# Selective state-space scan over level embeddings, then top-2 mixture-of-experts FFN

A Trainium2 kernel in raw Bass, and a series of changes to it. Each change is traced through the code, then its result is given.

The kernel runs in two phases on hand-placed semaphores. In the first, 4096 tokens pass in 8 chunks of 512 and 32 channel groups: the Tensor engine expands table rows by one-hot matmuls, the Scalar engine copies the decays out of PSUM, the Vector engine scans, and the Pool engine shares the products with C. The end-of-chunk work of the previous chunk (projection, layer norms, transposes, router logits, routing) is woven into fixed groups of the current one, the later routing steps into those of the next, with `pre` as a two-bank PSUM buffer and `rows4` as its SBUF partner. Routed rows are scattered to `rows_dram` by expert. In the second phase every engine walks tiles of 256 rows through three rotating slots, and Pool adds the gated expert outputs into `out`.

## The inputs

The reference program's inputs, by name, type and shape:

~~~text
x: int32 [32, 128]
L0_tok_level_emb: float32 [32, 256]
L0_attn_w_in: float32 [512, 256]
L0_attn_b_in: float32 [512]
L0_attn_w_dt: float32 [256, 256]
L0_attn_b_dt: float32 [256]
L0_attn_A_log: float32 [256, 16]
L0_attn_w_B: float32 [16, 256]
L0_attn_b_B: float32 [16]
L0_attn_w_C: float32 [16, 256]
L0_attn_b_C: float32 [16]
L0_attn_D: float32 [256]
L0_attn_w_out: float32 [256, 256]
L0_attn_b_out: float32 [256]
L0_attn_gamma: float32 [256]
L0_attn_beta: float32 [256]
L0_ffn_router_w: float32 [8, 256]
L0_ffn_w1: float32 [8, 256, 1024]
L0_ffn_w2: float32 [8, 1024, 256]
~~~

## The kernel

This version passes the check below. Parts that the changes do not touch are left out, as marked.

~~~python
import concourse.bass as bass
from concourse import mybir
from contextlib import ExitStack
BATCH, SEQ = 32, 128
NTOK = BATCH * SEQ
LEVELS = 32
HID = 256
STATE = 16
FFN = 1024
EXPERTS = 8
TOPK = 2
CAP = max(1, int(1.25 * NTOK / EXPERTS * TOPK))
TOK_SCALE = 0.15
EPS = 1e-5
P = 128
GCH = P // STATE
GROUPS = HID // GCH
CHUNK = 512
NCHUNK = NTOK // CHUNK
TILES = CHUNK // P
COPIES = 3 * LEVELS
TT = 256
REGION = TOPK * CAP
DUMMY_ROW = EXPERTS * REGION
FTILES = (TOPK * NTOK + EXPERTS * (TT - 1)) // TT
NROWS = DUMMY_ROW + TT
XW = HID + EXPERTS + 1
INIT_PARTS = 9
DROP = 1.0e6
X_UP = 16.0
W_UP = 64.0
H_UP = 16.0
def channel_order():
    order = []
    for half in range(2):
        for row in range(P):
            strip, block, e = row // 32, (row % 32) // GCH, row % GCH
            order.append(half * P + (4 * block + strip) * GCH + e)
    return order
def program(nc, x_tok, level_emb, w_inT, b_in, w_dtT, b_dt, a_log, w_BT, b_B, w_CT, b_C, d_skip,
            w_outT, b_out, gamma, beta, router_wT, w1, w2, out):
    f32, bf16, f16, i32 = mybir.dt.float32, mybir.dt.bfloat16, mybir.dt.float16, mybir.dt.int32
    ALU, ACT, AX = mybir.AluOpType, mybir.ActivationFunctionType, mybir.AxisListType
    ctx = ExitStack()
    with ctx:
        def sb(name, shape, dt=f32):
            return ctx.enter_context(nc.sbuf_tensor(name, shape, dt))
        def ps(name, shape, dt=f32):
            return ctx.enter_context(nc.psum_tensor(name, shape, dt))
        def sem(name):
            return ctx.enter_context(nc.semaphore(name))
        level_dram = nc.dram_tensor("level_scratch", [BATCH, SEQ], f32, kind="Internal").ap()
        rows_dram = nc.dram_tensor("dispatch_rows", [NROWS, XW], f32, kind="Internal").ap()
        WSEC = 2 * FFN
        weights = sb("weights", [P, EXPERTS * 4 * WSEC], f16)
        W1H, W1L, W2H, W2L = range(4)
        def wsec(e, which, at, n):
            return weights[:, bass.ds((e * 4 + which) * WSEC + at, n)]
        scratch = weights[:, 4 * 4 * WSEC:].bitcast(f32)
        T_N = HID * STATE
# ... lines 61 to 67 left out
        def part(phase, n, dt=f32):
            words = n if dt in (f32, i32) else n // 2
            at = used[phase]
            used[phase] += words
            assert used[phase] <= arena_n
            a = arena[:, at:at + words]
            return a if dt == f32 else a.bitcast(dt)
        TA, TB, TC, TZ, TDX, TRB, THB = 0, T_N, 2 * T_N, 2 * T_N + P, 2 * T_N + P + HID, 2 * T_N + P + 2 * HID, 2 * T_N + P + 3 * HID
        NTAB = 2 * T_N + P + 4 * HID
        SMALL = NTAB - TC
        table = part(0, NTAB, bf16)[0:COPIES, :]
        onehot = part(0, NTOK, bf16)[0:COPIES, :]
        HRING, ARING = 16, 4
# ... lines 81 to 85 left out
        PIECE = FFN // 2
        PIECES = 8
        stage = part(0, 2 * PIECE)
        FR = 3
# ... lines 90 to 95 left out
        def hslot(q):
            half, k = divmod(q % HRING, HRING // 2)
            return h_ring[half][:, k * CHUNK:(k + 1) * CHUNK]
        def aslot(q):
            return a_all[:, (q % ARING) * CHUNK:(q % ARING + 1) * CHUNK]
# ... lines 101 to 125 left out
        def tmp(parts, *dims):
            n = 1
            for d in dims:
                n *= d
            at = pro_at[0]
            pro_at[0] += n
            assert pro_at[0] <= 2 * WSEC
            return pro[0:parts, at:at + n]
# ... lines 134 to 139 left out
        NP = HID + 2 * STATE
# ... lines 141 to 157 left out
        NE = EXPERTS
# ... lines 159 to 168 left out
        kept = sb("kept", [P, TILES, 2, NE])
        slot = sb("slot", [P, TILES, NE])
        mul1 = sb("mul1", [P, TILES, 2, NE])
        mul2 = sb("mul2", [P, TILES, 2, NE])
        red1 = sb("red1", [P, TILES, 2])
        red2 = sb("red2", [P, TILES, 2])
        drop = sb("drop", [P, TILES, 2])
        slot_i = sb("slot_i", [P, TILES, 2], i32)
        NT10 = REGION // TT
        FT = FTILES + FR
        thr = sb("thr", [1, NT10])
        tile_no = sb("tile_no", [1, FT])
        one8 = sb("one8", [1, NE])
        stage_at = [0]
        def row(n):
            at = stage_at[0]
            stage_at[0] += n
            assert stage_at[0] <= 2 * PIECE
            return stage[0:1, at:at + n]
        le = row(FT * NE).rearrange("p (i e) -> p i e", e=NE)
        le2 = row(FT * NE).rearrange("p (i e) -> p i e", e=NE)
        gt = row(NE * NT10).rearrange("p (e k) -> p e k", e=NE)
        cnt, n8, nt, ntc = row(2 * NE), row(NE), row(NE), row(NE)
        ex, bel, rw1, rw2 = row(FT), row(FT), row(FT), row(FT)
        tile_expert = sb("tile_expert", [1, FT], i32)
        tile_row = sb("tile_row", [1, FT], i32)
        tile_count = sb("tile_count", [1, 1], i32)
        tgate = [part(1, 2) for k in range(FR)]
        gate = [part(1, 2) for k in range(FR)]
        tok_i = [part(1, 2, i32) for k in range(FR)]
        bank = [ps(f"bank{k}", [P, CHUNK]) for k in range(4)]
        misc = ps("misc", [P, CHUNK])
        xbank, bbank = bank[0:2], bank[2:4] + [misc]
        ybank = ps("ybank", [P, CHUNK])
        pre = ps("pre", [P, TILES * HID])
        logit_ps = pre[:, 0:TILES * NE].rearrange("p (j e) -> p j e", e=NE)
# ... lines 205 to 226 left out
        w_hi, w_lo = sem("w_hi"), sem("w_lo")
        tiles_ready, scan_phase_over = sem("tiles_ready"), sem("scan_phase_over")
        f_in = [sem(f"f_in{k}") for k in range(FR)]
        f_tp, f_xT, f_h, f_g, f_hi, f_lo, f_y, f_tg, f_gate, f_meta, f_ys, f_out = [
            sem(f"f_{k}") for k in ("tp", "xT", "h", "g", "hi", "lo", "y", "tg", "gate", "meta", "ys", "out")]
        XPER = GROUPS + 4
        def xpos(q):
            return q if q < 4 else (q + 2 if q < 18 else q + 3)
        C_POS, Z_POS = 4, (20, 35)
        VEC_MULS = [q for q in range(GROUPS) if q % 4 == 3]
        POOL_MULS = [q for q in range(GROUPS) if q not in VEC_MULS]
        def muls_before(group_list, q):
            return sum(1 for k in group_list if k < q)
        S_GATE, S_STATS1, S_GAMMA, S_H = (21, 5), (10, 11, 12, 12), 13, 17
        S_STATS2, S_NORM2, S_LOW, S_CHOOSE, S_PLACE = 19, 22, 27, 30, 36
        A_STD1, A_STD2, A_NORM2, A_HIGH, A_TURNED = 16, 23, 25, 27, (28, 30)
        T_PROJECT, T_BASE, T_TURN, T_LOGITS, T_COUNT = (7, 9, 10, 11), 17, (27, 29), (29, 31), 36
        P_SEND = 11
        T_SUM = 8
        def piece_slot(k):
            return 2 + 3 * k
        def wait(eng, s, n):
            if not isinstance(n, int) or n > 0:
                eng.wait_ge(s, n)
        def chunks(eng, body):
            body(0, True, False, False)
            body(1, True, True, False)
            with eng.Fori(2, NCHUNK) as c:
                body(c, True, True, True)
            body(NCHUNK, False, True, True)
            body(NCHUNK + 1, False, False, True)
        def tile_steps(eng, step, ahead_=0):
            count = eng.value_load(tile_count[0:1, 0:1], min_val=1, max_val=FTILES)
            def guarded(m, u):
                with eng.If(count > FR * m + u + ahead_):
                    step(m, u)
                eng.end_ifs()
            step(0, 0)
            for u in range(1, FR):
                guarded(0, u)
            with eng.Fori(1, FTILES // FR) as m:
                for u in range(FR):
                    guarded(m, u)
        def ahead(m, u, k):
            return FR * (m + (u + k) // FR) + (u + k) % FR, (u + k) % FR, m + (u + k) // FR
        block = ctx.enter_context(nc.Block())
        @block.sync
        def _(sp_):
            dma = sp_.dma_start
            dma(x_int, x_tok).then_inc(ld_tok, 16)
            for k in range(3):
                dma(emb[k * LEVELS:(k + 1) * LEVELS, :], level_emb).then_inc(ld_emb, 16)
# ... lines 279 to 286 left out
            dma(expA, a_log.rearrange("d n -> (d n)").partition_broadcast(COPIES)).then_inc(ld_a, 16)
            sp_.wait_ge(p_hot, 1)
            dma(level_dram, lev_c).then_inc(lev_out, 16)
            sp_.wait_ge(lev_out, 16)
            dma(lev_all, level_dram.rearrange("b t -> (b t)").partition_broadcast(COPIES)).then_inc(lev_back, 16)
            dma(d_b, d_skip.partition_broadcast(COPIES)).then_inc(ld_d, 16)
# ... lines 293 to 296 left out
            dma(rw[:, :, :], router_wT.rearrange("(c p) n -> p c n", p=P)).then_inc(ld_g, 16)
            sp_.wait_ge(consts2, 1)
            blk = NROWS // TT // INIT_PARTS
            for k in range(INIT_PARTS):
# ... lines 301 to 304 left out
            def load_piece(c, k):
                wait(sp_, w_lo, PIECES * c + k - 1)
                dst = stage[:, (k % 2) * PIECE:(k % 2 + 1) * PIECE]
                if k < 4:
                    src = w1[bass.ds(c, 1), (k // 2) * P:(k // 2 + 1) * P, (k % 2) * PIECE:(k % 2 + 1) * PIECE]
                    dma(dst, src.rearrange("e p n -> p (e n)")).then_inc(w_loaded[k % 2], 16)
                else:
                    src = w2[bass.ds(c, 1), (k - 4) * 2 * P:(k - 3) * 2 * P, :].rearrange("e (j p) n -> p (e j) n", p=P)
                    dma(dst.rearrange("p (j n) -> p j n", j=2), src).then_inc(w_loaded[k % 2], 16)
            def store_h(cp):
                sp_.wait_ge(h_ready, TILES * cp + TILES)
                dma(out[bass.ds(cp * CHUNK, CHUNK), :].rearrange("(j p) n -> p j n", p=P), rows4[:, :, :]).then_inc(h_stored, 16)
            def body(c, main, prev, prev2):
                for q in range(GROUPS):
                    if prev:
                        for k in range(PIECES):
                            if q == max(piece_slot(k - 2), 0):
                                load_piece(c - 1, k)
                        if q == S_H + 1:
                            store_h(c - 1)
            chunks(sp_, body)
            sp_.wait_ge(scattered, 16 * 2 * TILES * NCHUNK)
            sp_.wait_ge(tiles_ready, 1)
            sp_.wait_ge(scan_phase_over, 4)
            def load_x(i, s, first):
                if not first:
                    sp_.wait_ge(f_tp, i - FR + 1)
                    sp_.wait_ge(f_meta, i - FR + 1)
                row = sp_.value_load(tile_row[0:1, bass.ds(i, 1)], min_val=0, max_val=DUMMY_ROW)
                dma(x_in[s], rows_dram[bass.ds(row, TT), :].rearrange("(s p) w -> p s w", p=P)).then_inc(f_in[s], 16)
            for i in range(FR):
                load_x(i, i, True)
            tile_steps(sp_, lambda m, u: load_x(FR * (m + 1) + u, u, False), 1)
        @block.gpsimd
        def _(pool):
            g = nc.gpsimd
            n = [0]
            def link(ins):
                ins.then_inc(consts, 1)
                n[0] += 1
                pool.wait_ge(consts, n[0])
            def diag(t, last=False):
                link(g.memset(t[:, :], 0.0))
                link(g.affine_select(out=t[:, :], in_=t[:, :], compare_op=ALU.not_equal, fill=1.0, base=0,
                                     pattern=[[-1, P]], channel_multiplier=1))
# ... lines 350 to 379 left out
            link(g.iota(init_row[:, :, XW - 1:XW].bitcast(i32), pattern=[[P, 2], [0, 1]], base=NTOK, channel_multiplier=1))
            pool.drain().then_inc(consts2, 1)
            last_row, last_sum = pool.to_reg(DUMMY_ROW - 1), pool.to_reg(NTOK + TT - 1)
            rows_sent, sums_sent = pool.alloc_register("rows_sent"), pool.alloc_register("sums_sent")
            pool.reg_mov(rows_sent, 0)
            pool.reg_mov(sums_sent, 0)
            def mul(c, q):
                pool.wait_ge(scan_done, GROUPS * c + q + 1)
                if q == POOL_MULS[0]:
                    pool.wait_ge(x_copied, XPER * c + C_POS + 2)
                g.tensor_tensor(hslot(q), hslot(q), c_sb, ALU.mult).then_inc(mul_p, 1)
            def send(cp, j, k):
                if j == 0 and k == 0:
                    pool.wait_ge(route_done, cp + 1)
                    pool.reg_add(rows_sent, rows_sent, 16 * TOPK * TILES)
                    pool.wait_ge(rows_init, 16 * (2 * INIT_PARTS + 1))
                g.indirect_dma_start(
                    out=rows_dram, out_offset=bass.IndirectOffsetOnAxis(slot_i[:, j, k:k + 1], 0),
                    in_=payload[:, j, :], in_offset=None, bounds_check=last_row,
                    oob_is_err=False).then_inc(scattered, 16)
            def body(c, main, prev, prev2):
                pairs = [(j, k) for j in range(TILES) for k in range(TOPK)]
                for q in POOL_MULS:
                    if main:
                        mul(c, q)
                    if prev2 and q >= P_SEND and pairs:
                        send(c - 2, *pairs.pop(0))
            chunks(pool, body)
            pool.drain().then_inc(scan_phase_over, 1)
            def step(m, u):
                i, s, _ = ahead(m, u, 0)
                pool.wait_ge(f_ys, i + 1)
                pool.wait_ge(f_meta, i + 1)
                if not isinstance(i, int) or i > 0:
                    pool.wait_ge(f_out, sums_sent)
                pool.reg_add(sums_sent, sums_sent, 32)
                pool.wait_ge(h_stored, 16 * NCHUNK)
                for k in range(2):
                    g.indirect_dma_start(
                        out=out, out_offset=bass.IndirectOffsetOnAxis(tok_i[s][:, k:k + 1], 0),
                        in_=y_sb[s][:, k, :], in_offset=None, compute_op=ALU.add,
                        bounds_check=last_sum, oob_is_err=True).then_inc(f_out, 16)
            pool.wait_ge(tiles_ready, 1)
            tile_steps(pool, step)
            pool.wait_ge(scattered, rows_sent)
            pool.wait_ge(f_out, sums_sent)
        @block.scalar
        def _(act):
            A = nc.scalar.activation
            act.wait_ge(p_var, 1)
            A(nrm[0:COPIES, 1, 0:1], nrm[0:COPIES, 0, 0:1], ACT.Sqrt).then_inc(p_std, 1)
            act.wait_ge(ld_a, 16)
            A(expA, expA, ACT.Exp).then_inc(p_eA, 1)
# ... lines 433 to 436 left out
            def split(k, v, hi):
                act.wait_ge(p_v, k + 1)
                A(hi, v, ACT.Copy).then_inc(p_hi, 1)
                act.wait_ge(p_r, k + 1)
                A(hi, v, ACT.Copy).then_inc(p_mid, 1)
# ... lines 442 to 446 left out
            def copy_decay(c, q):
                act.wait_ge(x_ready, XPER * c + xpos(q) + 1)
                wait(act, scan_done, GROUPS * c + q - (ARING - 1))
                dst = aslot(q).rearrange("p (b t) -> p b t", t=SEQ)[:, :, 1:]
                src = xbank[xpos(q) % 2][:, :].rearrange("p (b t) -> p b t", t=SEQ)[:, :, 1:]
                A(dst, src, ACT.Copy).then_inc(x_copied, 1)
            def copy_c(c):
                wait(act, mul_v, len(VEC_MULS) * c)
                wait(act, mul_p, len(POOL_MULS) * c)
                for k in range(2):
                    act.wait_ge(x_ready, XPER * c + C_POS + k + 1)
                    A(c_sb[:, k * TT:(k + 1) * TT], xbank[(C_POS + k) % 2][:, 0:TT], ACT.Copy).then_inc(x_copied, 1)
            def copy_z(c, half):
                act.wait_ge(x_ready, XPER * c + Z_POS[half] + 1)
                wait(act, v_done, 2 * c + half - 1)
                A(z_sb, xbank[Z_POS[half] % 2][:, :], ACT.Copy).then_inc(x_copied, 1)
            def weight_hi(c, k):
                if isinstance(c, int) and c == NCHUNK - 1 and k == 0:
                    act.wait_ge(sum_done, 8 * NCHUNK)
                act.wait_ge(w_loaded[k % 2], 16 * (PIECES // 2 * c + k // 2 + 1))
                which, at = (W1H, k * PIECE) if k < 4 else (W2H, (k - 4) * PIECE)
                A(wsec(c, which, at, PIECE), stage[:, (k % 2) * PIECE:(k % 2 + 1) * PIECE], ACT.Copy, scale=W_UP).then_inc(w_hi, 1)
            def end_op(cp, q):
# ... lines 470 to 472 left out
                if q == A_STD2:
                    act.wait_ge(var2, cp + 1)
                    A(nrm[:, 1, :], nrm[:, 0, :], ACT.Sqrt).then_inc(std2, 1)
                if q == A_NORM2:
                    act.wait_ge(nrm2, cp + 1)
                    act.wait_ge(h_stored, 16 * (cp + 1))
                if q in (A_NORM2, A_NORM2 + 1):
                    for j in range(2 * (q - A_NORM2), 2 * (q - A_NORM2) + 2):
                        A(rows4[:, j, :], rows4[:, j, :], ACT.Identity, bias=nrm[:, 3, j:j + 1],
                          scale=nrm[:, 2, j:j + 1]).then_inc(x2_ready, 1)
                if q == A_HIGH:
                    act.wait_ge(x2_ready, TILES * cp + TILES)
                    wait(act, scattered, 16 * 2 * TILES * cp)
                    A(x_hi, rows4[:, :, :], ACT.Copy, scale=X_UP).then_inc(hi_ready, 1)
                for k in range(2):
                    if q == A_TURNED[k]:
                        act.wait_ge(xT_ready, 2 * cp + k + 1)
                        wait(act, logit_ready, 2 * cp + k)
                        A(x2T, pre[:, k * CHUNK:(k + 1) * CHUNK].rearrange("p (j c t) -> p j c t", j=2, c=2),
                          ACT.Copy).then_inc(xT_copied, 1)
            def body(c, main, prev, prev2):
                for q in range(GROUPS):
                    if main:
                        copy_decay(c, q)
                        if q == 3:
                            copy_c(c)
                        if q == 17:
                            copy_z(c, 0)
                        if q == 31:
                            copy_z(c, 1)
                    if prev:
                        for k in range(PIECES):
                            if q == piece_slot(k):
                                weight_hi(c - 1, k)
                        end_op(c - 1, q)
            chunks(act, body)
            act.drain().then_inc(scan_phase_over, 1)
            act.wait_ge(scan_phase_over, 4)
            def take_x(i, s, m):
                act.wait_ge(f_in[s], 16 * (m + 1))
                e = act.value_load(tile_expert[0:1, bass.ds(i, 1)], min_val=0, max_val=NE - 1)
                wait(act, f_gate, i - FR + 1)
                A(tgate[s][:, :].unsqueeze(2), x_in[s][:, :, bass.ds(HID + e, 1)], ACT.Tanh, scale=0.5).then_inc(f_tg, 1)
                act.wait_ge(f_tp, i + 1)
                wait(act, f_h, 4 * (i - FR + 1))
                A(x_T[s], xTp16, ACT.Copy).then_inc(f_xT, 1)
            def activate(i, s):
                for b in range(4):
                    act.wait_ge(f_h, 4 * i + b + 1)
                    wait(act, f_lo, 4 * (i - 1) + b + 1)
                    A(g_sb[b], bank[b][:, :], ACT.Gelu, scale=1.0 / (X_UP * W_UP)).then_inc(f_g, 1)
                    act.wait_ge(f_g, 4 * i + b + 1)
                    if b == 0:
                        wait(act, f_y, i - FR + 1)
                    A(h_hi[s][:, 2 * b:2 * b + 2, :], g_sb[b].rearrange("p (j t) -> p j t", j=2), ACT.Copy,
                      scale=H_UP).then_inc(f_hi, 1)
            act.wait_ge(tiles_ready, 1)
            take_x(0, 0, 0)
            activate(0, 0)
            take_x(1, 1, 0)
            def step(m, u):
                i1, s1, _ = ahead(m, u, 1)
                i2, s2, m2 = ahead(m, u, 2)
                activate(i1, s1)
                take_x(i2, s2, m2)
            tile_steps(act, step)
        @block.vector
        def _(dve):
            v = nc.vector
            n = [0]
            base = [0]
            def done(ins):
                ins.then_inc(vstep, 1)
                n[0] += 1
            def after():
                dve.wait_ge(vstep, base[0] + n[0])
            def link(ins):
                done(ins)
                after()
# ... lines 552 to 618 left out
            def parts(k, val, hi, dst):
                dve.wait_ge(p_hi, k + 1)
                v.scalar_tensor_tensor(val, hi, not_first[:, :], val, ALU.mult, ALU.add).then_inc(p_r, 1)
                dve.wait_ge(p_mid, k + 1)
                v.scalar_tensor_tensor(dst, hi, last_copy[:, :], val, ALU.mult, ALU.add).then_inc(p_tab, 1)
# ... lines 624 to 637 left out
            def scan(c, q):
                dve.wait_ge(x_copied, XPER * c + xpos(q) + 1)
                dve.wait_ge(b_ready, GROUPS * c + q + 1)
                if q % 4 == 0:
                    wait(dve, sum_done, 8 * c + q // 4 - HRING // 4 + 1)
                v.tensor_tensor_scan(hslot(q), aslot(q), bbank[q % 3][:, :], 0.0, ALU.mult, ALU.add).then_inc(scan_done, 1)
            def mul(c, q):
                dve.wait_ge(scan_done, GROUPS * c + q + 1)
                dve.wait_ge(x_copied, XPER * c + C_POS + 2)
                v.tensor_tensor(hslot(q), hslot(q), c_sb, ALU.mult).then_inc(mul_v, 1)
            def gate_z(c, half):
                dve.wait_ge(sum_done, 8 * c + 4 * half + 4)
                dve.wait_ge(x_copied, XPER * c + Z_POS[half] + 1)
                wait(dve, pre_ready, 4 * c)
                v.tensor_tensor(v_sb[:, half * CHUNK:(half + 1) * CHUNK], ybank[:, :],
                                z_sb, ALU.mult).then_inc(v_done, 1)
            def weight_lo(c, k):
                dve.wait_ge(w_hi, PIECES * c + k + 1)
                hi, lo, at = (W1H, W1L, k * PIECE) if k < 4 else (W2H, W2L, (k - 4) * PIECE)
                v.scalar_tensor_tensor(wsec(c, lo, at, PIECE), stage[:, (k % 2) * PIECE:(k % 2 + 1) * PIECE], W_UP,
                                       wsec(c, hi, at, PIECE), ALU.mult, ALU.subtract).then_inc(w_lo, 1)
            def stats(src, j):
                done(v.bn_stats(bn6[:, j, :], src))
            def aggregate():
                after()
                done(v.tensor_copy(carried[:, :], bn6[:, 0, 0:1]))
                for j in range(TILES):
                    done(v.bn_aggr(mv[:, j, :], bn6[:, j, :]))
            def variance(ready):
                after()
                v.tensor_scalar(nrm[:, 0, :], mv[:, :, 1], EPS, None, ALU.add).then_inc(ready, 1)
            def end_op(cp, q):
                for j in range(TILES):
                    if q == S_STATS1[j]:
                        dve.wait_ge(pre_ready, TILES * cp + 2 * (j // 2) + 2)
                        stats(pre[:, j * HID:(j + 1) * HID], j)
                if q == S_GAMMA:
                    aggregate()
                if q in (S_GAMMA, S_GAMMA + 1):
                    if q == S_GAMMA:
                        wait(dve, xT_ready, 2 * cp)
                        after()
                    for j in range(2 * (q - S_GAMMA), 2 * (q - S_GAMMA) + 2):
                        v.scalar_tensor_tensor(rows4[:, j, :], pre[:, j * HID:(j + 1) * HID], mv[:, j, 0:1],
                                               gamma_b[:, :], ALU.subtract, ALU.mult).then_inc(t1_ready, 1)
                    if q == S_GAMMA:
                        variance(var1)
                if q == S_H - 1:
                    dve.wait_ge(std1, cp + 1)
                    done(v.reciprocal(nrm[:, 2, :], nrm[:, 1, :]))
                if q in (S_H, S_H + 1):
                    if q == S_H:
                        after()
                        dve.wait_ge(t1_ready, TILES * cp + TILES)
                        dve.wait_ge(hb_ready, cp + 1)
                    for j in range(2 * (q - S_H), 2 * (q - S_H) + 2):
                        v.scalar_tensor_tensor(rows4[:, j, :], rows4[:, j, :], nrm[:, 2, j:j + 1],
                                               pre[:, j * HID:(j + 1) * HID], ALU.mult, ALU.add).then_inc(h_ready, 1)
# ... lines 696 to 751 left out
            CHOOSE_STEPS, PLACE_STEPS = 13, 12
# ... lines 753 to 785 left out
            def routing(cp, q, odd):
                i = 2 * (q - S_CHOOSE) + odd
                if 0 <= i < CHOOSE_STEPS:
                    choose(cp, i)
                i = 2 * (q - S_PLACE) + odd
                if 0 <= i < PLACE_STEPS:
                    place(cp, i)
            def body(c, main, prev, prev2):
                for q in range(GROUPS):
                    if main:
                        scan(c, q)
                    if prev:
                        routing(c - 1, q, 0)
                    if prev2:
                        routing(c - 2, q + GROUPS, 0)
                    if prev and q == 0:
                        mul(c - 1, VEC_MULS[-1])
                    if main:
                        for k in VEC_MULS:
                            if q == max(k, 4) + 1:
                                mul(c, k)
                        if q == S_GATE[0]:
                            gate_z(c, 0)
                    if prev:
                        for k in range(PIECES):
                            if q == piece_slot(k):
                                weight_lo(c - 1, k)
                        if q == S_GATE[1]:
                            gate_z(c - 1, 1)
                        end_op(c - 1, q)
                        routing(c - 1, q, 1)
                    if prev2:
                        routing(c - 2, q + GROUPS, 1)
            LN_STEPS, CHOOSE_COUNT, PLACE_COUNT = TILES + (1 + TILES) + 1, 14, 15
            PER_BODY = 2 * LN_STEPS + CHOOSE_COUNT + PLACE_COUNT
# ... lines 821 to 830 left out
            body(NCHUNK, False, True, True)
            body(NCHUNK + 1, False, False, True)
            link(v.tensor_scalar(cnt[:, :], seen[0:1, TILES, :], float(CAP), None, ALU.min))
            link(v.tensor_tensor(n8[:, :], cnt[:, 0:NE], cnt[:, NE:2 * NE], ALU.add))
            link(v.tensor_tensor(gt[:, :, :], n8[:, :].unsqueeze(2).to_broadcast([1, NE, NT10]),
                                 thr[:, :].unsqueeze(1).to_broadcast([1, NE, NT10]), ALU.is_gt))
            link(v.tensor_reduce(nt[:, :], gt[:, :, :], AX.X, ALU.add))
            link(v.tensor_tensor_scan(ntc[:, :], one8[:, :], nt[:, :], 0.0, ALU.mult, ALU.add))
            link(v.tensor_tensor(le[:, :, :], tile_no[:, :].unsqueeze(2).to_broadcast([1, FT, NE]), ntc[:, :].unsqueeze(1).to_broadcast([1, FT, NE]), ALU.is_ge))
            link(v.tensor_tensor(le2[:, :, :], le[:, :, :], nt[:, :].unsqueeze(1).to_broadcast([1, FT, NE]), ALU.mult))
            link(v.tensor_reduce(ex[:, :], le[:, :, :], AX.X, ALU.add))
            link(v.tensor_reduce(bel[:, :], le2[:, :, :], AX.X, ALU.add))
            link(v.tensor_tensor(rw1[:, :], tile_no[:, :], bel[:, :], ALU.subtract))
            link(v.tensor_scalar(rw2[:, :], ex[:, :], float(REGION), None, ALU.mult))
            link(v.scalar_tensor_tensor(bel[:, :], rw1[:, :], float(TT), rw2[:, :], ALU.mult, ALU.add))
            link(v.tensor_scalar(tile_row[:, :], bel[:, :], float(DUMMY_ROW), None, ALU.min))
            link(v.tensor_copy(tile_count[:, :], ntc[:, NE - 1:NE]))
            v.tensor_scalar(tile_expert[:, :], ex[:, :], float(NE - 1), None, ALU.min).then_inc(tiles_ready, 1)
            dve.drain().then_inc(scan_phase_over, 1)
            dve.wait_ge(scan_phase_over, 4)
            def low_half(i, s):
                for b in range(4):
                    dve.wait_ge(f_hi, 4 * i + b + 1)
                    if b == 0:
                        wait(dve, f_y, i - FR + 1)
                    pair = "p (j t) -> p j t"
                    v.scalar_tensor_tensor(h_lo[s][:, 2 * b:2 * b + 2, :], g_sb[b].rearrange(pair, j=2), H_UP,
                                           h_hi[s][:, 2 * b:2 * b + 2, :], ALU.mult, ALU.subtract).then_inc(f_lo, 1)
            def meta(i, s, m):
                back = 0.5 / (H_UP * W_UP)
                dve.wait_ge(f_tg, i + 1)
                wait(dve, f_ys, i - FR + 1)
                v.tensor_scalar(gate[s][:, :], tgate[s][:, :], back, back, ALU.mult, ALU.add).then_inc(f_gate, 1)
                dve.wait_ge(f_in[s], 16 * (m + 1))
                wait(dve, f_out, 32 * (i - FR + 1))
                v.tensor_copy(tok_i[s][:, :].unsqueeze(2), x_in[s][:, :, XW - 1:XW].bitcast(i32)).then_inc(f_meta, 1)
            def evacuate(i, s):
                dve.wait_ge(f_y, i + 1)
                dve.wait_ge(f_gate, i + 1)
                wait(dve, f_out, 32 * (i - FR + 1))
                last = None
                for k in range(2):
                    last = v.tensor_scalar(y_sb[s][:, k, :], yb[s][:, k * HID:(k + 1) * HID], gate[s][:, k:k + 1], None, ALU.mult)
                last.then_inc(f_ys, 1)
            meta(0, 0, 0)
            low_half(0, 0)
            meta(1, 1, 0)
            def step(m, u):
                i, s, _ = ahead(m, u, 0)
                i1, s1, _ = ahead(m, u, 1)
                i2, s2, m2 = ahead(m, u, 2)
                low_half(i1, s1)
                evacuate(i, s)
                meta(i2, s2, m2)
            tile_steps(dve, step)
        @block.tensor
        def _(pe):
            mm = nc.tensor.matmul
            pe.wait_ge(consts2, 1)
            pe.wait_ge(p_x0, 1)
            for k in range(2):
                last = nc.tensor.transpose(misc[:, k * COPIES:(k + 1) * COPIES], x0[:, k * P:(k + 1) * P], ident[0:COPIES, 0:COPIES])
            last.then_inc(p_x0T, 1)
            pe.wait_ge(p_x0Ts, 1)
# ... lines 895 to 909 left out
            def hot_cols(c, at, n):
                return onehot[:, bass.ds(c * CHUNK + at, n)]
            def expand(c, pos_, lhsT, at=0, n=CHUNK):
                wait(pe, x_copied, XPER * c + pos_ - 1)
                mm(xbank[pos_ % 2][:, 0:n], lhsT, hot_cols(c, at, n), start=True, stop=True).then_inc(x_ready, 1)
            def expand_decay(c, q):
# ... lines 916 to 923 left out
            def expand_input(c, q):
                wait(pe, scan_done, GROUPS * c + (q - 2 if q > 2 else (-1, 0, -2)[q]))
                mm(bbank[q % 3][:, :], table[:, TB + q * P:TB + (q + 1) * P], hot_cols(c, 0, CHUNK),
                   start=True, stop=True).then_inc(b_ready, 1)
            def sum_states(c, b):
                half, blk = b // 4, b % 4
                if blk == 0:
                    wait(pe, v_done, 2 * c + half)
                    mm(ybank[:, :], table[:, TDX + half * P:TDX + (half + 1) * P], hot_cols(c, 0, CHUNK), start=True, stop=False)
                q1 = 4 * b + 4
# ... lines 934 to 938 left out
            def project_out(cp, j):
                if j == 0:
                    pe.wait_ge(v_done, 2 * cp + 2)
                    wait(pe, cnt_taken, cp)
                o = pre[:, j * HID:(j + 1) * HID]
                for half in range(2):
                    at = half * CHUNK + j * P
                    mm(o, v_sb[:, at:at + P], wo[:, half, :], start=(half == 0), stop=False)
                mm(o, hot_cols(cp, j * P, P), table[:, TRB:TRB + HID], start=False, stop=True).then_inc(pre_ready, 1)
            def row_base_terms(cp):
                pe.wait_ge(t1_ready, TILES * cp + TILES)
                for j in range(TILES):
                    last = mm(pre[:, j * HID:(j + 1) * HID], hot_cols(cp, j * P, P), table[:, THB:THB + HID], start=True, stop=True)
                last.then_inc(hb_ready, 1)
            def turn_x2(cp, part_):
                pe.wait_ge(x2_ready, TILES * cp + 2 * part_ + 2)
                for j in (2 * part_, 2 * part_ + 1):
                    for k in range(2):
                        at = j * HID + k * P
                        last = nc.tensor.transpose(pre[:, at:at + P], rows4[:, j, k * P:(k + 1) * P], ident[:, :])
                last.then_inc(xT_ready, 1)
            def logits(cp, part_):
                pe.wait_ge(xT_copied, 2 * cp + part_ + 1)
                for j in range(2):
                    for k in range(2):
                        last = mm(logit_ps[:, 2 * part_ + j, :], x2T[:, j, k, :], rw[:, k, :], start=(k == 0), stop=(k == 1))
                last.then_inc(logit_ready, 1)
            def count_pairs(cp):
                pe.wait_ge(hot_ready, cp + 1)
                oh = hot[:, :, :, :].rearrange("p j k e -> p (j k e)")
                mm(cnt_ps[:, 0, :], tri[:, :], oh, start=True, stop=True)
                mm(cnt_ps[:, 1, :], ones[:, :], oh, start=True, stop=True).then_inc(cnt_ready, 1)
            def body(c, main, prev, prev2):
                for q in range(GROUPS):
                    if main:
                        for k in ((0, 1) if q == 0 else (q + 1,)):
                            if k < GROUPS:
                                expand_decay(c, k)
                        expand_input(c, q)
                        if q >= T_SUM and (q - T_SUM) % 4 == 0:
                            sum_states(c, (q - T_SUM) // 4)
                    if prev:
                        if q < T_SUM and q % 4 == 0:
                            sum_states(c - 1, (q + GROUPS - T_SUM) // 4)
                        for j in range(TILES):
                            if q == T_PROJECT[j]:
                                project_out(c - 1, j)
                        if q == T_BASE:
                            row_base_terms(c - 1)
                        for k in range(2):
                            if q == T_TURN[k]:
                                turn_x2(c - 1, k)
                            if q == T_LOGITS[k]:
                                logits(c - 1, k)
                    if prev2 and q + GROUPS == T_COUNT:
                        count_pairs(c - 2)
            chunks(pe, body)
            pe.drain().then_inc(scan_phase_over, 1)
            pe.wait_ge(scan_phase_over, 4)
            pe.wait_ge(tiles_ready, 1)
            pe.wait_ge(w_lo, PIECES * NCHUNK)
            def expert_of(i):
                return pe.value_load(tile_expert[0:1, bass.ds(i, 1)], min_val=0, max_val=NE - 1)
            def turn_rows(i, s, m):
                pe.wait_ge(f_in[s], 16 * (m + 1))
                wait(pe, f_xT, i)
                for k in range(2):
                    halves = x_in[s][:, k, 0:HID].bitcast(f16)
                    for l in range(2):
                        for c in range(2):
                            last = nc.tensor.transpose(xTp16[:, l, c, k * P:(k + 1) * P],
                                                       halves[:, l * HID + c * P:l * HID + (c + 1) * P], ident16[:, :])
                last.then_inc(f_tp, 1)
            def first_product(i, s):
                e = expert_of(i)
                pe.wait_ge(f_xT, i + 1)
                for j in range(8):
                    b = j // 2
                    if j % 2 == 0:
                        wait(pe, f_g, 4 * (i - 1) + b + 1)
                    o = bank[b][:, (j % 2) * TT:(j % 2 + 1) * TT]
                    for c in range(2):
                        at = c * FFN + j * P
                        wh, wl = wsec(e, W1H, at, P), wsec(e, W1L, at, P)
                        mm(o, wh, x_T[s][:, 0, c, :], start=(c == 0), stop=False)
                        mm(o, wh, x_T[s][:, 1, c, :], start=False, stop=False)
                        last = mm(o, wl, x_T[s][:, 0, c, :], start=False, stop=(c == 1))
                    if j % 2 == 1:
                        last.then_inc(f_h, 1)
            def second_product(i, s):
                e = expert_of(i)
                pe.wait_ge(f_lo, 4 * i + 4)
                wait(pe, f_ys, i - FR + 1)
                for k in range(2):
                    o = yb[s][:, k * HID:(k + 1) * HID]
                    for j in range(8):
                        hh, hl = h_hi[s][:, j, k * P:(k + 1) * P], h_lo[s][:, j, k * P:(k + 1) * P]
                        wh, wl = wsec(e, W2H, j * HID, HID), wsec(e, W2L, j * HID, HID)
                        mm(o, hh, wh, start=(j == 0), stop=False)
                        mm(o, hh, wl, start=False, stop=False)
                        last = mm(o, hl, wh, start=False, stop=(j == 7))
                last.then_inc(f_y, 1)
            turn_rows(0, 0, 0)
            first_product(0, 0)
            turn_rows(1, 1, 0)
            def step(m, u):
                i, s, _ = ahead(m, u, 0)
                i1, s1, _ = ahead(m, u, 1)
                i2, s2, m2 = ahead(m, u, 2)
                first_product(i1, s1)
                turn_rows(i2, s2, m2)
                second_product(i, s)
            tile_steps(pe, step)
def kernel(**inputs):
    import numpy as np
    import concourse.bacc as bacc
    from concourse.bass_utils import run_bass_kernel_spmd
    order = np.array(channel_order())
    a = {k: np.asarray(v) for k, v in inputs.items()}
    z_rows = HID + order
    w_in = np.concatenate([a["L0_attn_w_in"][:HID], a["L0_attn_w_in"][z_rows]], axis=0)
    b_in = np.concatenate([a["L0_attn_b_in"][:HID], a["L0_attn_b_in"][z_rows]], axis=0)
    laid = {
        "x_tok": a["x"], "level_emb": a["L0_tok_level_emb"], "w_inT": w_in.T, "b_in": b_in,
        "w_dtT": a["L0_attn_w_dt"].T, "b_dt": a["L0_attn_b_dt"], "a_log": a["L0_attn_A_log"],
        "w_BT": a["L0_attn_w_B"].T, "b_B": a["L0_attn_b_B"], "w_CT": a["L0_attn_w_C"].T, "b_C": a["L0_attn_b_C"],
        "d_skip": a["L0_attn_D"], "w_outT": a["L0_attn_w_out"].T[order], "b_out": a["L0_attn_b_out"],
        "gamma": a["L0_attn_gamma"], "beta": a["L0_attn_beta"], "router_wT": a["L0_ffn_router_w"].T,
        "w1": a["L0_ffn_w1"], "w2": a["L0_ffn_w2"],
    }
    nc = bacc.Bacc("TRN2", target_bir_lowering=False, num_devices=1)
    arrays, args = {}, []
    for name, value in laid.items():
        value = np.ascontiguousarray(value)
        arrays[f"in_{name}"] = value
        args.append(nc.dram_tensor(f"in_{name}", value.shape, mybir.dt.from_np(value.dtype), kind="ExternalInput").ap())
    out = nc.dram_tensor("out_0", (NTOK + TT, HID), mybir.dt.float32, kind="ExternalOutput").ap()
    program(nc, *args, out)
    r = run_bass_kernel_spmd(nc, [arrays], core_ids=[0])
    return r.results[0]["out_0"][:NTOK].reshape(BATCH, SEQ, HID)
~~~

## The check

Each version is built for the chip and then run in the instruction-level simulator with its race detector on. The run must end, and the outputs must be finite and agree with the reference within bounds. A version can fail by a data race (a PSUM bank conflict among them), a semaphore race, a deadlock, NaN or inf, wrong values, a read of memory that it has not written, or a refusal by the build. The simulator fills memory that was never written with NaN and refuses most reads of bytes that still belong to an earlier tile.

## Change 1, to the kernel above

~~~diff
--- before.py
+++ after.py
@@ -175,7 +175,7 @@
         drop = sb("drop", [P, TILES, 2])
         slot_i = sb("slot_i", [P, TILES, 2], i32)
         NT10 = REGION // TT
-        FT = FTILES + FR
+        FT = FTILES + 1
         thr = sb("thr", [1, NT10])
         tile_no = sb("tile_no", [1, FT])
         one8 = sb("one8", [1, NE])
@@ -192,7 +192,6 @@
         ex, bel, rw1, rw2 = row(FT), row(FT), row(FT), row(FT)
         tile_expert = sb("tile_expert", [1, FT], i32)
         tile_row = sb("tile_row", [1, FT], i32)
-        tile_count = sb("tile_count", [1, 1], i32)
         tgate = [part(1, 2) for k in range(FR)]
         gate = [part(1, 2) for k in range(FR)]
         tok_i = [part(1, 2, i32) for k in range(FR)]
@@ -255,18 +254,6 @@
                 body(c, True, True, True)
             body(NCHUNK, False, True, True)
             body(NCHUNK + 1, False, False, True)
-        def tile_steps(eng, step, ahead_=0):
-            count = eng.value_load(tile_count[0:1, 0:1], min_val=1, max_val=FTILES)
-            def guarded(m, u):
-                with eng.If(count > FR * m + u + ahead_):
-                    step(m, u)
-                eng.end_ifs()
-            step(0, 0)
-            for u in range(1, FR):
-                guarded(0, u)
-            with eng.Fori(1, FTILES // FR) as m:
-                for u in range(FR):
-                    guarded(m, u)
         def ahead(m, u, k):
             return FR * (m + (u + k) // FR) + (u + k) % FR, (u + k) % FR, m + (u + k) // FR
         block = ctx.enter_context(nc.Block())
@@ -334,7 +321,9 @@
                 dma(x_in[s], rows_dram[bass.ds(row, TT), :].rearrange("(s p) w -> p s w", p=P)).then_inc(f_in[s], 16)
             for i in range(FR):
                 load_x(i, i, True)
-            tile_steps(sp_, lambda m, u: load_x(FR * (m + 1) + u, u, False), 1)
+            with sp_.Fori(1, FTILES // FR) as m:
+                for u in range(FR):
+                    load_x(FR * m + u, u, False)
         @block.gpsimd
         def _(pool):
             g = nc.gpsimd
@@ -419,8 +408,11 @@
                         out=out, out_offset=bass.IndirectOffsetOnAxis(tok_i[s][:, k:k + 1], 0),
                         in_=y_sb[s][:, k, :], in_offset=None, compute_op=ALU.add,
                         bounds_check=last_sum, oob_is_err=True).then_inc(f_out, 16)
-            pool.wait_ge(tiles_ready, 1)
-            tile_steps(pool, step)
+            for u in range(FR):
+                step(0, u)
+            with pool.Fori(1, FTILES // FR) as m:
+                for u in range(FR):
+                    step(m, u)
             pool.wait_ge(scattered, rows_sent)
             pool.wait_ge(f_out, sums_sent)
         @block.scalar
@@ -533,9 +525,17 @@
             def step(m, u):
                 i1, s1, _ = ahead(m, u, 1)
                 i2, s2, m2 = ahead(m, u, 2)
-                activate(i1, s1)
-                take_x(i2, s2, m2)
-            tile_steps(act, step)
+                if not isinstance(m, int) or i1 < FTILES:
+                    activate(i1, s1)
+                if not isinstance(m, int) or i2 < FTILES:
+                    take_x(i2, s2, m2)
+            for u in range(FR):
+                step(0, u)
+            with act.Fori(1, FTILES // FR - 1) as m:
+                for u in range(FR):
+                    step(m, u)
+            for u in range(FR):
+                step(FTILES // FR - 1, u)
         @block.vector
         def _(dve):
             v = nc.vector
@@ -844,7 +844,6 @@
             link(v.tensor_scalar(rw2[:, :], ex[:, :], float(REGION), None, ALU.mult))
             link(v.scalar_tensor_tensor(bel[:, :], rw1[:, :], float(TT), rw2[:, :], ALU.mult, ALU.add))
             link(v.tensor_scalar(tile_row[:, :], bel[:, :], float(DUMMY_ROW), None, ALU.min))
-            link(v.tensor_copy(tile_count[:, :], ntc[:, NE - 1:NE]))
             v.tensor_scalar(tile_expert[:, :], ex[:, :], float(NE - 1), None, ALU.min).then_inc(tiles_ready, 1)
             dve.drain().then_inc(scan_phase_over, 1)
             dve.wait_ge(scan_phase_over, 4)
@@ -879,10 +878,18 @@
                 i, s, _ = ahead(m, u, 0)
                 i1, s1, _ = ahead(m, u, 1)
                 i2, s2, m2 = ahead(m, u, 2)
-                low_half(i1, s1)
+                if not isinstance(m, int) or i1 < FTILES:
+                    low_half(i1, s1)
                 evacuate(i, s)
-                meta(i2, s2, m2)
-            tile_steps(dve, step)
+                if not isinstance(m, int) or i2 < FTILES:
+                    meta(i2, s2, m2)
+            for u in range(FR):
+                step(0, u)
+            with dve.Fori(1, FTILES // FR - 1) as m:
+                for u in range(FR):
+                    step(m, u)
+            for u in range(FR):
+                step(FTILES // FR - 1, u)
         @block.tensor
         def _(pe):
             mm = nc.tensor.matmul
@@ -1045,10 +1052,18 @@
                 i, s, _ = ahead(m, u, 0)
                 i1, s1, _ = ahead(m, u, 1)
                 i2, s2, m2 = ahead(m, u, 2)
-                first_product(i1, s1)
-                turn_rows(i2, s2, m2)
+                if not isinstance(m, int) or i1 < FTILES:
+                    first_product(i1, s1)
+                if not isinstance(m, int) or i2 < FTILES:
+                    turn_rows(i2, s2, m2)
                 second_product(i, s)
-            tile_steps(pe, step)
+            for u in range(FR):
+                step(0, u)
+            with pe.Fori(1, FTILES // FR - 1) as m:
+                for u in range(FR):
+                    step(m, u)
+            for u in range(FR):
+                step(FTILES // FR - 1, u)
 def kernel(**inputs):
     import numpy as np
     import concourse.bacc as bacc
~~~

The change drops `tile_count` and the guarded `tile_steps`, so every engine runs all `FTILES` tiles, and it shortens `FT` to `FTILES + 1`. Two things are to be checked: whether tiles beyond the last used one get valid `tile_row` and `tile_expert` values and add nothing to real rows of `out`, and whether every wait in the unrolled last steps has its matching increment.

`FTILES` is 39 and `FT` is 40; `load_x` runs for 0 to 2, then for `FR * m + u` up to 38. For a tile past the last used one all eight `ALU.is_ge` comparisons hold, so `ex` is 8, `tile_expert` is capped at 7 and `tile_row` at `DUMMY_ROW`, 20480. No `send` writes there, because `last_row` is 20479. The `init_row` iota numbers its tokens from `NTOK`, 4096 to 4351, and the host returns only `[:NTOK]`. Such tiles therefore add nothing to a real row.

On Scalar, the prologue does `take_x` for 0 and 1 and `activate` for 0. Steps 0 to 38 then add tile i+1 and tile i+2 while these are below 39; the `Fori` ends at step 35, whose i+2 is 37. Vector and Tensor follow the same scheme, and `evacuate`, `second_product` and the Pool step run 39 times.

Each stage thus runs 39 times. The last waits are `f_lo` at 156, `f_ys` and `f_meta` at 39 and `f_in[2]` at 208, which equal 4·39, 39 and 16·13 increments. Every load is consumed, and Pool ends on `f_out` at 39·32.

Verdict: it passes the check.

Result: the version passed the check.

## Change 2, on top of change 1

~~~diff
--- before.py
+++ after.py
@@ -675,7 +675,7 @@
                     aggregate()
                 if q in (S_GAMMA, S_GAMMA + 1):
                     if q == S_GAMMA:
-                        wait(dve, xT_ready, 2 * cp)
+                        wait(dve, xT_ready, cp)
                         after()
                     for j in range(2 * (q - S_GAMMA), 2 * (q - S_GAMMA) + 2):
                         v.scalar_tensor_tensor(rows4[:, j, :], pre[:, j * HID:(j + 1) * HID], mv[:, j, 0:1],
~~~

The change lowers the count that the Vector engine awaits on `xT_ready` before it rewrites `rows4`, from `2 * cp` to `cp`. Two things are to be checked: whether all `turn_x2` reads of `rows4` for the previous chunk have finished before that write, and whether the earlier `pre_ready` waits, with `project_out` behind `turn_x2` on the Tensor engine, order the two.

`turn_x2` runs at groups 27 and 29 and increments `xT_ready` each time, so each chunk adds two. A count of `cp` is reached when about half of the earlier calls are done: for `cp` = 2 it holds after chunk 0 alone. By itself this wait no longer covers the reads of `rows4` for chunk `cp` - 1.

The Vector stream reaches `S_GAMMA`, group 13, only after the `S_STATS1` groups 10 to 12. There it waits for `pre_ready` at 4·cp + 2 and then 4·cp + 4. Those increments come from `project_out(cp, j)`, issued by the Tensor engine at groups 7, 9, 10 and 11 of body cp + 1, while `turn_x2(cp - 1, 1)` was issued at group 29 of body cp.

The Trainium skill, page "TensorE: Matmul & The Clock Gate", states that matmuls, of which a transpose is one form, start and complete in program order. Once `pre_ready` reaches 4·cp + 2, every transpose of chunk cp - 1 has read its rows. For cp = 0 there is no earlier reader, so the write to `rows4` is ordered after every earlier `turn_x2` read of it.

Verdict: it passes the check.

Result: the version passed the check.

## Change 3, to the kernel above

~~~diff
--- before.py
+++ after.py
@@ -255,10 +255,10 @@
                 body(c, True, True, True)
             body(NCHUNK, False, True, True)
             body(NCHUNK + 1, False, False, True)
-        def tile_steps(eng, step, ahead_=0):
+        def tile_steps(eng, step):
             count = eng.value_load(tile_count[0:1, 0:1], min_val=1, max_val=FTILES)
             def guarded(m, u):
-                with eng.If(count > FR * m + u + ahead_):
+                with eng.If(count > FR * m + u):
                     step(m, u)
                 eng.end_ifs()
             step(0, 0)
@@ -326,6 +326,9 @@
             sp_.wait_ge(scattered, 16 * 2 * TILES * NCHUNK)
             sp_.wait_ge(tiles_ready, 1)
             sp_.wait_ge(scan_phase_over, 4)
+            rows_read = [sp_.alloc_register(f"rows_read{s}") for s in range(FR)]
+            for s in range(FR):
+                sp_.reg_mov(rows_read[s], 0)
             def load_x(i, s, first):
                 if not first:
                     sp_.wait_ge(f_tp, i - FR + 1)
@@ -334,7 +337,7 @@
                 dma(x_in[s], rows_dram[bass.ds(row, TT), :].rearrange("(s p) w -> p s w", p=P)).then_inc(f_in[s], 16)
             for i in range(FR):
                 load_x(i, i, True)
-            tile_steps(sp_, lambda m, u: load_x(FR * (m + 1) + u, u, False), 1)
+            tile_steps(sp_, lambda m, u: load_x(FR * (m + 1) + u, u, False))
         @block.gpsimd
         def _(pool):
             g = nc.gpsimd
~~~

The change removes the `ahead_` offset, so the sync engine's guard admits one more `load_x`, and it sets up `rows_read` registers that nothing updates. Two things are to be checked: whether the additional load's `tile_row` index and its `f_tp` and `f_meta` waits can be satisfied, and whether a load into `x_in` that no engine consumes is sure to land before the kernel ends.

Call the loaded `count` N. The Sync engine's step j loads tile j + 3 and is now admitted for j up to N - 1, so the furthest tile is N + 2. With N at most 39 that is 41, inside `FT` = 42, and `tile_row[:, :]` is written in full. Its waits ask for `f_tp` and `f_meta` at N. `turn_rows` and `meta` run for tiles 0 to N + 1 and bring both semaphores to N + 2, so the load is issued.

The consumers `take_x`, `turn_rows` and `meta` reach tile i + 2 in step i, and their last step is N - 1, so they stop at tile N + 1. Tile N + 2 goes into slot (N + 2) % 3 and adds 16 to that `f_in[s]`, and no engine waits for that value. `tile_steps` is the last line of the Sync stream, `rows_read` stays 0 and enters no wait, and Pool ends on `scattered` and `f_out` only.

The Trainium skill, page "DMA: Bandwidth & Descriptors", names the completion semaphore as the ordering that an author has. Here the program ends with an `f_in` increment that nothing is ordered after.

Verdict: it fails with a semaphore race.

Result: the version failed with a semaphore race.

~~~text
SemaphoreRace: The program ends on core 0 but no engine of the core is ordered after these semaphore increments. Wait for each on core 0 before the program ends (a plain Pool drain also waits for Pool's own DMAs):
  semaphore $170 f_in1: SP (I-387) (incremented it to 192)
~~~

## Change 4, on top of change 1

~~~diff
--- before.py
+++ after.py
@@ -175,7 +175,7 @@
         drop = sb("drop", [P, TILES, 2])
         slot_i = sb("slot_i", [P, TILES, 2], i32)
         NT10 = REGION // TT
-        FT = FTILES + 1
+        FT = FTILES + FR
         thr = sb("thr", [1, NT10])
         tile_no = sb("tile_no", [1, FT])
         one8 = sb("one8", [1, NE])
~~~

The change sets `FT` back to `FTILES + FR`, which lengthens `tile_no`, `tile_expert`, `tile_row` and the scratch rows made by `row`. Two things are to be checked: whether all the scratch rows still fit in the `2 * PIECE` words of `stage`, and whether every entry that the engines load from `tile_row` and `tile_expert` is written and in range.

`FT` becomes 42. The scratch rows take `le` and `le2` at 42·8 = 336 words each, `gt` at 8·10 = 80, `cnt` at 16, `n8`, `nt` and `ntc` at 8 each, and `ex`, `bel`, `rw1` and `rw2` at 42 each. The sum is 336 + 336 + 80 + 16 + 24 + 168 = 960. `2 * PIECE` is 1024, so the assertion in `row` holds.

The engines load indices 0 to 38: `load_x` goes up to `FR * 12 + 2`, and the other engines skip indices from `FTILES` on. `tile_row[:, :]` and `tile_expert[:, :]` are each written by one Vector instruction over all 42 entries. The `link` on `tile_row` waits for its completion, the write of `tile_expert` increments `tiles_ready`, and Sync, Scalar and Tensor wait for `tiles_ready` before their loops.

For a used tile, `rw1` counts from the first tile of its expert, so the row is at least 0, and `ALU.min` caps it at `DUMMY_ROW`. `tile_expert` is a count of comparisons, at least 0 and capped at 7. All loaded values lie in the ranges given to `value_load`.

Verdict: it passes the check.

Result: the version passed the check.

## Change 5, to the kernel above

~~~diff
--- before.py
+++ after.py
@@ -486,7 +486,7 @@
                     A(x_hi, rows4[:, :, :], ACT.Copy, scale=X_UP).then_inc(hi_ready, 1)
                 for k in range(2):
                     if q == A_TURNED[k]:
-                        act.wait_ge(xT_ready, 2 * cp + k + 1)
+                        act.wait_ge(xT_ready, cp + 1)
                         wait(act, logit_ready, 2 * cp + k)
                         A(x2T, pre[:, k * CHUNK:(k + 1) * CHUNK].rearrange("p (j c t) -> p j c t", j=2, c=2),
                           ACT.Copy).then_inc(xT_copied, 1)
@@ -533,9 +533,17 @@
             def step(m, u):
                 i1, s1, _ = ahead(m, u, 1)
                 i2, s2, m2 = ahead(m, u, 2)
-                activate(i1, s1)
-                take_x(i2, s2, m2)
-            tile_steps(act, step)
+                if not isinstance(m, int) or i1 < FTILES:
+                    activate(i1, s1)
+                if not isinstance(m, int) or i2 < FTILES:
+                    take_x(i2, s2, m2)
+            for u in range(FR):
+                step(0, u)
+            with act.Fori(1, FTILES // FR - 1) as m:
+                for u in range(FR):
+                    step(m, u)
+            for u in range(FR):
+                step(FTILES // FR - 1, u)
         @block.vector
         def _(dve):
             v = nc.vector
@@ -675,7 +683,7 @@
                     aggregate()
                 if q in (S_GAMMA, S_GAMMA + 1):
                     if q == S_GAMMA:
-                        wait(dve, xT_ready, 2 * cp)
+                        wait(dve, xT_ready, cp)
                         after()
                     for j in range(2 * (q - S_GAMMA), 2 * (q - S_GAMMA) + 2):
                         v.scalar_tensor_tensor(rows4[:, j, :], pre[:, j * HID:(j + 1) * HID], mv[:, j, 0:1],
@@ -844,7 +852,6 @@
             link(v.tensor_scalar(rw2[:, :], ex[:, :], float(REGION), None, ALU.mult))
             link(v.scalar_tensor_tensor(bel[:, :], rw1[:, :], float(TT), rw2[:, :], ALU.mult, ALU.add))
             link(v.tensor_scalar(tile_row[:, :], bel[:, :], float(DUMMY_ROW), None, ALU.min))
-            link(v.tensor_copy(tile_count[:, :], ntc[:, NE - 1:NE]))
             v.tensor_scalar(tile_expert[:, :], ex[:, :], float(NE - 1), None, ALU.min).then_inc(tiles_ready, 1)
             dve.drain().then_inc(scan_phase_over, 1)
             dve.wait_ge(scan_phase_over, 4)
~~~

The change lowers two `xT_ready` wait counts, runs the Scalar engine's tile steps unguarded, and deletes the write of `tile_count`. Two things are to be checked: whether `xT_ready` at `cp + 1` proves that the half of `pre` copied into `x2T` has been transposed, and whether `tile_count` holds a defined value when the other engines load it in `tile_steps`.

`turn_x2(cp, part_)` still runs twice per chunk, at groups 27 and 29, and increments `xT_ready` each time. For chunk 0 the second copy, k = 1, now waits for `xT_ready` at 1, which part 0 alone supplies, and for `logit_ready` at 1. In group 29 the Tensor loop handles k = 0 first, so `logits(0, 0)` is issued before `turn_x2(0, 1)`.

When `logits(0, 0)` finishes, both waits hold and Scalar reads `pre[:, 512:1024]`, the second bank of `pre`. The Tensor engine is then writing the four transposes of part 1 into that bank, and nothing orders the two. The Trainium skill, page "PSUM — Partial Sum Buffer", says that two engines on one bank and quadrant collide, and that a colliding read mostly gets wrong data. This is a data race in the first chunk.

A second fault is `tile_count`: its only write is deleted, yet Sync, Pool, Vector and Tensor still load it in `tile_steps`. Those loads come after the scan phase, so the race on `pre` is met first. The lowered `S_GAMMA` wait is covered by `pre_ready`, whose producer `project_out` follows `turn_x2` on the Tensor engine.

Verdict: it fails with a data race.

Result: the version failed with a data race.

~~~text
PsumBankConflict: PSUM bank conflict (core 0): Activation READ(pre) and the earlier PE WRITE(pre) both use PSUM bank 7, partitions 0-31, and nothing orders them: the earlier instruction is PE instruction #228 and engine Activation is only synchronized with PE instructions through #224. Two engines may not access one 2048-byte PSUM bank within the same 32-partition quadrant at the same time, reads included and whether or not their bytes overlap (here partitions 0-127 on PE and 0-127 on Activation): the bank is one single-ported RAM per partition and the hardware does not arbitrate. On trn2 the NEFF runs to completion and NRT reports TRAINIUM_NC_ERROR_TYPE_PSUM_COLLISION (NRT_EXEC_COMPLETED_WITH_ERR, code 1004), a colliding read can return corrupted data and a colliding Activation or DVE write is mostly dropped; measured for every pairing of a PE write, an Activation read or write and a DVE read or write in one block, clean across quadrants and across banks. Order the two with a semaphore wait, or put them on different banks. (neuron-cc's scheduler fences such pairs, in a pass concourse does not run; Tile serializes the accesses to each PSUM bank.)
[cut]
~~~

## Change 6, to the kernel above

~~~diff
--- before.py
+++ after.py
@@ -255,10 +255,10 @@
                 body(c, True, True, True)
             body(NCHUNK, False, True, True)
             body(NCHUNK + 1, False, False, True)
-        def tile_steps(eng, step, ahead_=0):
+        def tile_steps(eng, step):
             count = eng.value_load(tile_count[0:1, 0:1], min_val=1, max_val=FTILES)
             def guarded(m, u):
-                with eng.If(count > FR * m + u + ahead_):
+                with eng.If(count > FR * m + u):
                     step(m, u)
                 eng.end_ifs()
             step(0, 0)
@@ -326,15 +326,19 @@
             sp_.wait_ge(scattered, 16 * 2 * TILES * NCHUNK)
             sp_.wait_ge(tiles_ready, 1)
             sp_.wait_ge(scan_phase_over, 4)
+            rows_read = [sp_.alloc_register(f"rows_read{s}") for s in range(FR)]
+            for s in range(FR):
+                sp_.reg_mov(rows_read[s], 0)
             def load_x(i, s, first):
                 if not first:
                     sp_.wait_ge(f_tp, i - FR + 1)
                     sp_.wait_ge(f_meta, i - FR + 1)
                 row = sp_.value_load(tile_row[0:1, bass.ds(i, 1)], min_val=0, max_val=DUMMY_ROW)
                 dma(x_in[s], rows_dram[bass.ds(row, TT), :].rearrange("(s p) w -> p s w", p=P)).then_inc(f_in[s], 16)
+                sp_.reg_add(rows_read[s], rows_read[s], 16)
             for i in range(FR):
                 load_x(i, i, True)
-            tile_steps(sp_, lambda m, u: load_x(FR * (m + 1) + u, u, False), 1)
+            tile_steps(sp_, lambda m, u: load_x(FR * (m + 1) + u, u, False))
         @block.gpsimd
         def _(pool):
             g = nc.gpsimd
~~~

The change removes the `ahead_` offset from the sync engine's guard, admitting one more `load_x`, and counts loads in `rows_read` registers. Two things are to be checked: whether every `x_in` load, including any that no engine consumes, is awaited before the kernel ends, and whether the furthest index stays within `tile_row` and its `f_tp` and `f_meta` counts are reached.

With N as the loaded `count`, the Sync guard `count > FR * m + u` admits steps 0 to N - 1, and step j loads tile j + 3. Tiles 0 to N + 2 are loaded, N + 3 in all. On the consuming side, step i of Scalar, Tensor and Vector takes tile i + 2, so `take_x`, `turn_rows` and `meta` end at tile N + 1. One load, tile N + 2, has no reader.

Each load now adds 16 to `rows_read[s]`, but that register appears only in `alloc_register`, `reg_mov` and `reg_add`; no `wait_ge` takes it. The Sync stream ends with `tile_steps`. The highest wait on the `f_in[s]` of slot (N + 2) % 3 belongs to tile N - 1, 16 below the last count, and Pool's closing waits name `scattered` and `f_out`.

The index is sound: N + 2 is at most 41 and `tile_row` has 42 entries. The counts are reached too, since the load needs `f_tp` and `f_meta` at N and both rise to N + 2. The load is therefore issued, and the program ends with its `f_in[s]` increment unordered, a semaphore race.

Verdict: it fails with a semaphore race.

Result: the version failed with a semaphore race.

~~~text
SemaphoreRace: The program ends on core 0 but no engine of the core is ordered after these semaphore increments. Wait for each on core 0 before the program ends (a plain Pool drain also waits for Pool's own DMAs):
  semaphore $170 f_in1: SP (I-394) (incremented it to 192)
~~~
